# A change to a kernel

A Trainium2 kernel in raw Bass. Each change is traced through the code before it is run; then its result is given, and at the end why.

## The inputs

From the reference program:

~~~python
kernel_name = 'mk_vit_tower_d1_tok_img768_r4_055f72'
~~~

The reference program's inputs, by name, type and shape:

~~~text
x: float32 [64, 12, 224, 224]
L0_tok_channel_weights: float32 [12, 192]
L0_attn_W_qkv: float32 [192, 576]
L0_attn_b_qkv: float32 [576]
L0_ffn_w_fc: float32 [768, 192]
L0_ffn_b_fc: float32 [768]
L0_ffn_w_proj: float32 [192, 768]
L0_ffn_b_proj: float32 [192]
L0_ffn_alpha_e: float32 [3]
L0_ffn_alpha_r: float32 [3]
~~~

## The kernel

This version passes the check below. Parts that the changes do not touch are left out, as marked.

~~~python
from contextlib import ExitStack
import numpy as np
import concourse.bass as bass
from concourse import mybir
F32 = mybir.dt.float32
F32R = mybir.dt.float32r
I32 = mybir.dt.int32
ALU = mybir.AluOpType
ACT = mybir.ActivationFunctionType
AX = mybir.AxisListType
IMAGES, CHANNELS, SIDE = 64, 12, 224
PATCH = 16
GRID = SIDE // PATCH
TOKENS = GRID * GRID
EMBED = 192
HIDDEN = 768
EPS = 1e-5
EMBED_CHOICES = (96, 144, 192)
RATIO_CHOICES = (2, 3, 4)
MIXES = len(EMBED_CHOICES) * len(RATIO_CHOICES)
GROUP = 4
GROUPS = IMAGES // GROUP
Q = 32
HALF = TOKENS // 2
PAIRS = 8
TILES = GROUP * CHANNELS // PAIRS
E2 = EMBED // 2
HT = HIDDEN // 128
PAIR_TOKENS = 2 * TOKENS
ONE_P = CHANNELS
CTX = CHANNELS
ONE_U = 2 * CHANNELS
BASIS = ONE_U + 1
ONE_F = BASIS
COLS = GROUP * CHANNELS
IMAGE_PAIR = 2 * CHANNELS
SEL_AT = 128
MASK_G = SEL_AT + TILES * IMAGE_PAIR
MASK_S, LO_ACT, LO_W = MASK_G + 128, MASK_G + 256, MASK_G + 257
FULL = LO_W + 1
ROW_P, ROW_C, ROW_ONE_U, ROW_ONE_P, ROW_ONE_F, ROW_IN = 0, 128, 256, 384, 512, 640
ROW_OUT = ROW_IN + EMBED
ROW_48 = ROW_OUT + HIDDEN
ROWS = ROW_48 + COLS
PAIR_MASK = TILES * 128
PAIRED = PAIR_MASK + COLS
SLOTS = 12
MAGIC = float(0x5F3759DF)
def constants():
    full = np.zeros((128, FULL), np.float32)
    full[:, :128] = np.eye(128)
# ... lines 52 to 81 left out
def build(nc, x, cw, wqkv, bqkv, wfc, bfc, wproj, bproj, alpha_e, alpha_r, const_full, const_rows, const_paired, out):
    with ExitStack() as ctx:
        def sb(name, shape, dt=F32):
            return ctx.enter_context(nc.sbuf_tensor(name, shape, dt))
        def sem(name):
            return ctx.enter_context(nc.semaphore(name))
# ... lines 88 to 108 left out
        score_mat = sb("score_mat", [128, 128])
# ... lines 110 to 114 left out
        xs = sb("xs", [128, TILES, GRID, SIDE])
        pooled = sb("pooled", [128, TILES, TOKENS])
        p_tok = sb("p_tok", [HALF, 2, GROUP, CHANNELS])
        context_rows = sb("context_rows", [128, TOKENS])
        u_tok = sb("u_tok", [HALF, 2, GROUP, Q])
        phat_tok = sb("phat_tok", [HALF, 2, GROUP, Q])
        uhat_tok = sb("uhat_tok", [HALF, 2, GROUP, 4, Q])
# ... lines 122 to 124 left out
        phat_rows = sb("phat_rows", [128, TOKENS])
        b_rows = sb("b_rows", [128, TOKENS])
        neg_max = sb("neg_max", [HALF, GROUP, 2])
        probs = sb("probs", [HALF, GROUP, 2, TOKENS])
        probs_t = sb("probs_t", [HALF, GROUP, 2, TOKENS])
        three_halves = sb("three_halves", [HALF, 2, 2 * GROUP])
        zero = sb("zero", [128, 1])
        row_inv = sb("row_inv", [HALF, 2, GROUP])
        u_rows = sb("u_rows", [128, TOKENS])
# ... lines 134 to 147 left out
        ps = ctx.enter_context(nc.psum_tensor("ps", [128, 8, 512], F32))
        HB, OB = 4, 6
# ... lines 150 to 161 left out
        setup_pool_self = sem("setup_pool_self")
        reduced = sem("reduced")
        pool_summed = sem("pool_summed")
        p_tok_ready = sem("p_tok_ready")
        stat_steps = sem("stat_steps")
        newton_steps = sem("newton_steps")
        phat_tok_ready = sem("phat_tok_ready")
        phat_turned = sem("phat_turned")
        phat_rows_ready = sem("phat_rows_ready")
        b_summed = sem("b_summed")
        b_rows_ready = sem("b_rows_ready")
# ... lines 173 to 176 left out
        probs_t_ready = sem("probs_t_ready")
        context_summed = sem("context_summed")
        context_rows_ready = sem("context_rows_ready")
        context_ready = sem("context_ready")
        p_in_u_ready = sem("p_in_u_ready")
        row_inv_ready = sem("row_inv_ready")
        u_tok_ready = sem("u_tok_ready")
        u_turned = sem("u_turned")
        u_rows_ready = sem("u_rows_ready")
        g2_summed = sem("g2_summed")
        uhat_tok_ready = sem("uhat_tok_ready")
        uhat_turned = sem("uhat_turned")
        uhat_hi_ready = sem("uhat_hi_ready")
        uhat_ready = sem("uhat_ready")
# ... lines 191 to 202 left out
        block = ctx.enter_context(nc.Block())
        def first(n):
            return isinstance(n, int) and n == 0
        @block.sync
        def _(sp):
            def load(n, t):
                sp.dma_start(xs[:, t], x_tiles[n, :, PAIRS * t:PAIRS * (t + 1)]).then_inc(x_landed[t], 16)
            def reload(n, t):
                sp.wait_ge(reduced, SLOTS * (n - 1) + 2 * t + 2)
                load(n, t)
            def send(m, half):
                sp.wait_ge(out_ready, 8 * m + 4 * half + 4)
                sp.dma_start(out_tiles[2 * m + half],
                             out_sb[0:HALF, half].rearrange("p (b h) e -> p b h e", b=2)).then_inc(out_sent[half], 16)
            def iteration(n, loads=True, sends=True):
                for t in range(TILES):
                    if loads:
                        reload(n + 1, t)
                    if sends and t == 3:
                        send(n - 3, 0)
                if sends:
                    send(n - 3, 1)
            load(0, 0)
            sp.dma_start(cr[:], const_rows).then_inc(cr_landed, 16)
            sp.dma_start(cw_sb[:], cw).then_inc(cw_landed, 16)
            sp.dma_start(cf[:], const_full).then_inc(cf_landed, 16)
            sp.dma_start(paired_sb, const_paired).then_inc(cf_landed, 16)
# ... lines 230 to 237 left out
            sp.dma_start(bproj_sb[:], bproj).then_inc(wproj_landed, 16)
            sp.dma_start(wproj_sb[:], wproj.rearrange("(k p) h -> p k h", k=2)).then_inc(wproj_landed, 16)
            for t in range(3, TILES):
                load(0, t)
            for n in range(3):
                iteration(n, sends=False)
            with sp.Fori(3, GROUPS - 1) as n:
                iteration(n)
            for n in range(GROUPS - 1, GROUPS + 3):
                iteration(n, loads=False)
            for half in range(2):
                sp.wait_ge(out_sent[half], 16 * GROUPS)
        @block.vector
        def _(dve):
# ... lines 252 to 260 left out
            def statistics(n, norm1, norm2):
# ... lines 262 to 265 left out
                    for h in range(2):
                        last = dve.tensor_tensor(prod[:, 0, h, :, 0:CHANNELS], p_tok[:, h], gram[:, h, 1], ALU.mult)
                if norm2:
                    dve.wait_ge(g2_summed, n - 1)
                    gram2 = ps[0:HALF, 1, 0:256].rearrange("p (h b r) -> p h b r", h=2, b=GROUP)
                    for h in range(2):
                        last = dve.tensor_tensor(prod[:, 1, h], u_tok[:, h, :, 0:BASIS], gram2[:, h, :, 0:BASIS],
# ... lines 273 to 289 left out
            def maxima(m):
                for b in range(GROUP):
                    dve.wait_ge(scores_ready, 4 * m + b + 1)
                    dve.tensor_reduce(neg_max[:, b, :],
                                      ps[0:HALF, b, 0:PAIR_TOKENS].rearrange("p (h k) -> p h k", h=2),
                                      AX.X, ALU.max, negate=True).then_inc(max_ready, 1)
            def context(m):
                dve.wait_ge(context_ready, m + 1)
                sums = ps[0:HALF, 2, 0:256].rearrange("p (h b r) -> p h b r", h=2, b=GROUP)
                dve.reciprocal(row_inv[:], sums[:, :, :, ONE_P]).then_inc(row_inv_ready, 1)
                dve.wait_ge(row_inv_ready, m + 1)
                for h in range(2):
                    last = dve.tensor_tensor(u_tok[:, h, :, CTX:ONE_U], sums[:, h, :, 0:CHANNELS],
                                             row_inv[:, h, :].unsqueeze(2).broadcast_to([HALF, GROUP, CHANNELS]),
                                             ALU.mult)
                last.then_inc(u_tok_ready, 1)
            def low_parts(f):
                dve.wait_ge(uhat_hi_ready, f + 1)
                if not first(f):
                    dve.wait_ge(hidden_summed, 12 * f)
                for k in range(2):
                    last = dve.scalar_tensor_tensor(
                        out=uhat_stack[:, PAIR_TOKENS * k:PAIR_TOKENS * (k + 1)],
                        in0=uhat_hi[:, PAIR_TOKENS * k:PAIR_TOKENS * (k + 1)].bitcast(F32),
                        scalar=cf[:, LO_ACT:LO_ACT + 1], in1=ps[:, 2 + k, 0:PAIR_TOKENS],
                        op0=ALU.mult, op1=ALU.add)
                last.then_inc(uhat_ready, 1)
# ... lines 317 to 361 left out
                        out=f_stack[:, 384 * k:384 * (k + 1)], in0=f_hi[:, 384 * k:384 * (k + 1)].bitcast(F32),
                        scalar=cf[:, LO_W:LO_W + 1], in1=ps[:, 4 + k, 0:384], op0=ALU.mult, op1=ALU.add)
                last.then_inc(setup_dve, 1)
            def iteration(n, new=True, attn=True, norm2=True, setup={}):
                for slot in range(SLOTS):
                    if new:
                        reduce_half(n, slot)
                    if slot in setup:
                        setup[slot]()
                    if slot == 1 and (attn or norm2):
                        statistics(n, attn, norm2)
                    if slot == 4 and norm2:
                        low_parts(n - 2)
                    if slot == 5 and attn:
                        maxima(n - 1)
                    if slot == 9 and attn:
                        context(n - 1)
            iteration(0, attn=False, norm2=False,
                      setup={0: setup_a, 2: setup_b, 4: setup_c, 6: setup_d, 8: setup_e})
            iteration(1, norm2=False)
            iteration(2)
            with dve.Fori(3, GROUPS) as n:
                iteration(n)
            iteration(GROUPS, new=False)
            iteration(GROUPS + 1, new=False, attn=False)
        @block.tensor
        def _(pe):
            def mm(o, a, b, start=True, stop=True):
                return pe.matmul(o, a, b, start=start, stop=stop)
# ... lines 391 to 474 left out
                last.then_inc(setup_pe, 1)
            def sum_rows(n, pair):
                first_tile = TILES // 2 * pair
                for t in range(first_tile, first_tile + TILES // 2):
                    pe.wait_ge(reduced, SLOTS * n + 2 * t + 2)
                for h in range(2):
                    o = ps[0:HALF, 0, 2 * COLS * h:2 * COLS * (h + 1)].rearrange("p (g c) -> p g c", g=2)[
                        :, :, IMAGE_PAIR * pair:IMAGE_PAIR * (pair + 1)]
                    for t in range(first_tile, first_tile + TILES // 2):
                        last = mm(o, pooled[:, t, HALF * h:HALF * (h + 1)], sel_gram[:, t], t == first_tile,
                                  t == first_tile + TILES // 2 - 1)
                last.then_inc(pool_summed, 1)
            def turn_phat(m):
                pe.wait_ge(phat_tok_ready, 2 * m + 2)
                for h in range(2):
                    last = pe.transpose(ps[:, 0, HALF * h:HALF * (h + 1)],
                                        phat_tok[:, h].rearrange("p b r -> p (b r)"), ident[0:HALF, 0:HALF])
                last.then_inc(phat_turned, 1)
            def apply_a(m):
                pe.wait_ge(phat_rows_ready, m + 1)
                mm(ps[:, 1, 0:TOKENS], score_mat[:], phat_rows[:]).then_inc(b_summed, 1)
            def scores(m):
                pe.wait_ge(b_rows_ready, m + 1)
                if not first(m):
                    pe.wait_ge(uhat_ready, m)
                for h in range(2):
                    for b in range(GROUP):
                        last = mm(ps[0:HALF, b, TOKENS * h:TOKENS * (h + 1)],
                                  phat_rows[Q * b:Q * (b + 1), HALF * h:HALF * (h + 1)], b_rows[Q * b:Q * (b + 1), :])
                        if h == 1:
                            last.then_inc(scores_ready, 1)
            def turn_probs(m):
                for b in range(GROUP):
                    pe.wait_ge(probs_ready, 4 * m + b + 1)
                    for k in range(2):
                        for h in range(2):
                            at = TOKENS * k + HALF * h
                            last = pe.transpose(ps[0:HALF, b, at:at + HALF],
                                                probs[:, b, h, HALF * k:HALF * (k + 1)], ident[0:HALF, 0:HALF])
                    last.then_inc(probs_turned, 1)
            def weigh(m):
                pe.wait_ge(probs_t_ready, 4 * m + 4)
                for k in range(2):
                    for b in range(GROUP):
                        last = mm(ps[Q * b:Q * (b + 1), 1, 0:TOKENS], phat_tok[:, k, b, :], probs_t[:, b, k, :],
                                  k == 0, k == 1)
                last.then_inc(context_summed, 1)
            def turn_context(m):
                pe.wait_ge(context_rows_ready, m + 1)
                for h in range(2):
                    last = pe.transpose(ps[0:HALF, 2, 128 * h:128 * (h + 1)],
                                        context_rows[:, HALF * h:HALF * (h + 1)], ident)
                last.then_inc(context_ready, 1)
            def turn_u(m):
                pe.wait_ge(u_tok_ready, m + 1)
                pe.wait_ge(p_in_u_ready, m + 1)
                for h in range(2):
                    last = pe.transpose(ps[:, 3, HALF * h:HALF * (h + 1)],
                                        u_tok[:, h].rearrange("p b r -> p (b r)"), ident[0:HALF, 0:HALF])
                last.then_inc(u_turned, 1)
            def apply_g2(m):
                pe.wait_ge(u_rows_ready, m + 1)
                for h in range(2):
                    last = mm(ps[0:HALF, 1, 128 * h:128 * (h + 1)], u_rows[:, HALF * h:HALF * (h + 1)], g2[:])
                last.then_inc(g2_summed, 1)
            def turn_uhat(m):
                pe.wait_ge(uhat_tok_ready, 2 * m + 2)
                for b in range(GROUP):
                    for h in range(2):
                        at = TOKENS * (b % 2) + HALF * h
                        last = pe.transpose(ps[:, 2 + b // 2, at:at + HALF],
                                            uhat_tok[:, h, b].rearrange("p c r -> p (c r)"),
                                            ident[0:HALF, 0:HALF])
                last.then_inc(uhat_turned, 1)
            def hidden(f, unit):
                if unit == 0:
                    pe.wait_ge(uhat_ready, f + 1)
                if not (first(f) and unit < 2):
                    pe.wait_ge(gelu_done, 12 * f + unit - 1)
                half, t = divmod(unit, HT)
                mm(ps[:, HB + unit % 2, 0:PAIR_TOKENS], f_stack[:, 128 * t:128 * (t + 1)],
                   uhat_stack[:, PAIR_TOKENS * half:PAIR_TOKENS * (half + 1)]).then_inc(hidden_summed, 1)
# ... lines 557 to 572 left out
                    last = mm(o, h_lo[:, half, t, at], w1_hi[:, t, :], False, t == HT - 1)
                    if t == HT - 1:
                        last.then_inc(out_summed, 1)
            UNITS2 = {5: (0, 1), 8: (2,), 9: (3, 4), 10: (5, 6), 11: (7, 8)}
            UNITS3 = {0: (9, 10), 1: (11,)}
            def iteration(n, new=True, attn=True, ffn2=True, ffn3=True):
                m = n - 1
                for slot in range(SLOTS):
                    if attn and slot == 0:
                        sum_rows(m, 1)
                    if attn and slot == 4:
                        apply_a(m)
                    if attn and slot == 5:
                        scores(m)
                    if attn and slot == 7:
                        turn_probs(m)
                    if attn and slot == 9:
                        turn_context(m)
                    if attn and slot == 10:
                        turn_u(m)
                    if attn and slot == 11:
                        apply_g2(m)
                    if new and slot == 11:
                        sum_rows(n, 0)
                    if slot < 5 and ffn3:
                        project(n - 3, 0, slot + 1)
                    if 5 <= slot < 11 and ffn3:
                        project(n - 3, 1, slot - 5)
                    if slot == 11 and ffn2:
                        project(n - 2, 0, 0)
                    if ffn2:
                        for unit in UNITS2.get(slot, ()):
                            hidden(n - 2, unit)
                    if ffn3:
                        for unit in UNITS3.get(slot, ()):
                            hidden(n - 3, unit)
                    if attn and slot == 3:
                        turn_phat(m)
                    if ffn2 and slot == 3:
                        turn_uhat(n - 2)
                    if attn and slot == 8:
                        weigh(m)
            setup()
            pe.wait_ge(setup_dve, 14)
            pe.wait_ge(setup_act, ACT_W1)
            pe.wait_ge(setup_pool, 4)
            iteration(0, attn=False, ffn2=False, ffn3=False)
            iteration(1, ffn2=False, ffn3=False)
            iteration(2, ffn3=False)
            with pe.Fori(3, GROUPS) as n:
                iteration(n)
            iteration(GROUPS, new=False)
            iteration(GROUPS + 1, new=False, attn=False)
            iteration(GROUPS + 2, new=False, attn=False, ffn2=False)
        @block.scalar
        def _(act):
            def setup():
# ... lines 630 to 655 left out
            def copy_p_tok(m):
                act.wait_ge(pool_summed, 2 * m + 2)
                if not first(m):
                    act.wait_ge(p_in_u_ready, m)
                sums = ps[0:HALF, 0, 0:4 * COLS].rearrange("p (h g c) -> p h g c", h=2, g=2)
                act.copy(p_tok[:].rearrange("p h b r -> p h (b r)"), sums[:, :, 0, :]).then_inc(p_tok_ready, 1)
            def copy_phat(m):
                act.wait_ge(phat_turned, m + 1)
                act.copy(phat_rows[:], ps[:, 0, 0:TOKENS]).then_inc(phat_rows_ready, 1)
            def copy_b(m):
                act.wait_ge(b_summed, m + 1)
                act.copy(b_rows[:], ps[:, 1, 0:TOKENS]).then_inc(b_rows_ready, 1)
            def exponentials(m):
                for b in range(GROUP):
                    act.wait_ge(max_ready, 4 * m + b + 1)
                    for h in range(2):
                        last = act.activation(probs[:, b, h, :], ps[0:HALF, b, TOKENS * h:TOKENS * (h + 1)], ACT.Exp,
                                              bias=neg_max[:, b, h:h + 1])
                    last.then_inc(probs_ready, 1)
# ... lines 675 to 679 left out
            def copy_context(m):
                act.wait_ge(context_summed, m + 1)
                act.copy(context_rows[:], ps[:, 1, 0:TOKENS]).then_inc(context_rows_ready, 1)
            def copy_u(m):
                act.wait_ge(u_turned, m + 1)
                if not first(m):
                    act.wait_ge(u_kept_ready[0], m)
                act.copy(u_rows[:], ps[:, 3, 0:TOKENS]).then_inc(u_rows_ready, 1)
            def copy_uhat(m):
                act.wait_ge(uhat_turned, m + 1)
                act.copy(uhat_hi[:].rearrange("p (k c) -> p k c", k=2),
                         ps[:, 2:4, 0:PAIR_TOKENS]).then_inc(uhat_hi_ready, 1)
            def gelu(f, unit):
                half, t = divmod(unit, HT)
                act.wait_ge(hidden_summed, 12 * f + unit + 1)
                if not (first(f) and unit < 4):
                    act.wait_ge(h_lo_ready, 12 * f + unit - 3)
                if t == 0 and not first(f):
                    act.wait_ge(out_summed, 8 * f - 4 + 4 * half)
                summed = ps[:, HB + unit % 2, 0:PAIR_TOKENS]
                act.activation(h_f32[:, unit % 4, :], summed, ACT.Gelu_apprx_tanh)
                act.activation(h_hi[:, half, t, :], summed, ACT.Gelu_apprx_tanh).then_inc(gelu_done, 1)
            def take_out(f, half, tile):
                act.wait_ge(out_summed, 8 * f + 4 * half + tile + 1)
                if tile == 0 and not first(f):
                    act.wait_ge(out_sent[half], 16 * f)
                act.copy(out_sb[0:HALF, half, tile, :], ps[0:HALF, OB + tile % 2, 0:EMBED]).then_inc(out_ready, 1)
            UNITS2 = {5: (0,), 8: (1,), 9: (2, 3), 10: (4, 5), 11: (6, 7)}
            UNITS3 = {0: (8, 9), 1: (10,), 2: (11,)}
            TAKES = {1: (0, 0), 2: (0, 1), 4: (0, 2), 5: (0, 3), 7: (1, 0), 8: (1, 1), 10: (1, 2), 11: (1, 3)}
            ATTENTION = {1: [copy_p_tok], 4: [copy_phat], 6: [exponentials], 7: [copy_probs], 9: [copy_context],
                         10: [copy_u]}
            def iteration(n, attn=True, ffn2=True, ffn3=True):
                m = n - 1
                for slot in range(SLOTS):
                    if attn:
                        for step in ATTENTION.get(slot, ()):
                            step(m)
                    if ffn2 and slot == 4:
                        copy_uhat(n - 2)
                    if attn and slot == 4:
                        copy_b(m)
                    if ffn3 and slot in TAKES:
                        take_out(n - 3, *TAKES[slot])
                    if ffn2:
                        for unit in UNITS2.get(slot, ()):
                            gelu(n - 2, unit)
                    if ffn3:
                        for unit in UNITS3.get(slot, ()):
                            gelu(n - 3, unit)
            setup()
            iteration(1, ffn2=False, ffn3=False)
            iteration(2, ffn3=False)
            with act.Fori(3, GROUPS) as n:
                iteration(n)
            iteration(GROUPS)
            iteration(GROUPS + 1, attn=False)
            iteration(GROUPS + 2, attn=False, ffn2=False)
        @block.gpsimd
        def _(pool):
            def setup():
                pool.memset(stat[:], 1.0).then_inc(setup_pool_self, 1)
                pool.memset(phat_tok[:], 0.0).then_inc(setup_pool_self, 1)
                pool.memset(u_tok[:], 0.0).then_inc(setup_pool_self, 1)
                pool.memset(uhat_tok[:], 0.0).then_inc(setup_pool_self, 1)
                pool.wait_ge(setup_pool_self, 4)
                pool.memset(phat_tok[:, :, :, ONE_P:ONE_P + 1], 1.0).then_inc(setup_pool_self, 1)
                pool.memset(u_tok[:, :, :, ONE_U:ONE_U + 1], 1.0).then_inc(setup_pool_self, 1)
                pool.memset(uhat_tok[:, :, :, :, ONE_F:ONE_F + 1].rearrange("p h b c r -> p (h b) c r"), 1.0).then_inc(setup_pool_self, 1)
                pool.wait_ge(setup_act, ACT_W0T)
                pool.tensor_tensor(w0t, w0t, coef, ALU.mult).then_inc(setup_pool, 1)
# ... lines 751 to 754 left out
                pool.memset(zero[:], 0.0).then_inc(setup_pool_self, 1)
                pool.memset(three_halves[:], 1.5).then_inc(setup_pool, 1)
                pool.wait_ge(setup_pool, 4)
                pool.wait_ge(setup_pool_self, 8)
            inv_std = stat[:, 2].rearrange("p k (h b) -> p k h b", h=2)
            def inverse_roots(n):
                at = 12 * (n - 1)
                pool.wait_ge(stat_steps, 4 * n)
                h, y = stat[:, 3], stat[:, 2]
                for step in range(3):
# ... lines 765 to 769 left out
                    pool.wait_ge(newton_steps, at + 4 * step + 3)
                    pool.tensor_tensor(y, y, newton[:], ALU.mult).then_inc(newton_steps, 1)
                    pool.wait_ge(newton_steps, at + 4 * step + 4)
            def scale_p():
                for h in range(2):
                    pool.tensor_tensor(phat_tok[:, h, :, 0:CHANNELS], p_tok[:, h],
                                       inv_std[:, 0, h, :].unsqueeze(2).broadcast_to([HALF, GROUP, CHANNELS]),
                                       ALU.mult).then_inc(phat_tok_ready, 1)
# ... lines 778 to 784 left out
            def low_part(f, unit):
                half, t = divmod(unit, HT)
                pool.wait_ge(gelu_done, 12 * f + unit + 1)
                pool.tensor_tensor(h_lo[:, half, t, :], h_f32[:, unit % 4, :], h_hi[:, half, t, :].bitcast(F32),
                                   ALU.subtract).then_inc(h_lo_ready, 1)
            def p_into_u(m):
                if not first(m):
                    pool.wait_ge(uhat_tok_ready, 2 * m)
                pool.tensor_tensor(u_tok[:, :, :, 0:CHANNELS].rearrange("p h b r -> p (h b) r"),
                                   p_tok[:].rearrange("p h b r -> p (h b) r"),
                                   zero[0:HALF, :].unsqueeze(2).broadcast_to([HALF, 2 * GROUP, CHANNELS]),
                                   ALU.add).then_inc(p_in_u_ready, 1)
            def keep_u(f, half):
                if half == 0:
                    pool.wait_ge(u_rows_ready, f + 1)
                else:
                    pool.wait_ge(u_kept_ready[0], f + 1)
                if not first(f):
                    pool.wait_ge(out_summed, 8 * f - 4 + 4 * half)
                    if half == 0:
                        pool.wait_ge(u_kept_ready[1], f)
                pool.tensor_tensor(u_kept[half][:], (u_rows, u_kept[0])[half][:],
                                   zero[:].broadcast_to([128, TOKENS]), ALU.add).then_inc(u_kept_ready[half], 1)
            def iteration(n, attn=True, ffn2=True, ffn3=True):
                if ffn3:
                    low_part(n - 3, 8)
                    keep_u(n - 3, 1)
                    low_part(n - 3, 9)
                if attn or ffn2:
                    inverse_roots(n)
                if attn:
                    scale_p()
                if ffn2:
                    scale_u()
                if ffn3:
                    low_part(n - 3, 10)
                    low_part(n - 3, 11)
                if attn:
                    p_into_u(n - 1)
                if ffn2:
                    keep_u(n - 2, 0)
                    for unit in range(8):
                        low_part(n - 2, unit)
            setup()
            iteration(1, ffn2=False, ffn3=False)
            iteration(2, ffn3=False)
            with pool.Fori(3, GROUPS) as n:
                iteration(n)
            iteration(GROUPS)
            iteration(GROUPS + 1, attn=False)
            iteration(GROUPS + 2, attn=False, ffn2=False)
def kernel(x, L0_tok_channel_weights, L0_attn_W_qkv, L0_attn_b_qkv, L0_ffn_w_fc, L0_ffn_b_fc, L0_ffn_w_proj,
           L0_ffn_b_proj, L0_ffn_alpha_e, L0_ffn_alpha_r):
    import concourse.bacc as bacc
    from concourse.bass_utils import run_bass_kernel_spmd
    full, rows, paired = constants()
    arrays = {
# ... lines 842 to 845 left out
        "alpha_r": np.tile(L0_ffn_alpha_r, len(EMBED_CHOICES)).reshape(-1, 1),
# ... lines 847 to 850 left out
    args = [nc.dram_tensor(k, v.shape, F32, kind="ExternalInput").ap() for k, v in arrays.items()]
    out = nc.dram_tensor("out", (IMAGES, TOKENS, EMBED), F32, kind="ExternalOutput").ap()
# ... lines 853 to 856 left out
~~~

## The check

Each version is built for the chip and then run in the instruction-level simulator with its race detector on. The run must end, and the outputs must be finite and agree with the reference within bounds. A version can fail by a data race, a semaphore race, a deadlock, NaN or inf, wrong values, a read of memory that it has not written, or a refusal by the build. The simulator fills memory that was never written with NaN and refuses most reads of bytes that still belong to an earlier tile.

## Change 1, to the kernel above

~~~diff
--- before.py
+++ after.py
@@ -45,6 +45,7 @@
 PAIR_MASK = TILES * 128
 PAIRED = PAIR_MASK + COLS
 SLOTS = 12
+LAG = 5
 MAGIC = float(0x5F3759DF)
 def constants():
     full = np.zeros((128, FULL), np.float32)
@@ -115,6 +116,8 @@
         xs = sb("xs", [128, TILES, GRID, SIDE])
         pooled = sb("pooled", [128, TILES, TOKENS])
         p_tok = sb("p_tok", [HALF, 2, GROUP, CHANNELS])
+        p_kept = sb("p_kept", [HALF, 2, GROUP, CHANNELS])
+        phat_kept = sb("phat_kept", [HALF, 2, GROUP, Q])
         context_rows = sb("context_rows", [128, TOKENS])
         u_tok = sb("u_tok", [HALF, 2, GROUP, Q])
         phat_tok = sb("phat_tok", [HALF, 2, GROUP, Q])
@@ -179,6 +182,8 @@
         context_rows_ready = sem("context_rows_ready")
         context_ready = sem("context_ready")
         p_in_u_ready = sem("p_in_u_ready")
+        p_kept_ready = sem("p_kept_ready")
+        phat_kept_ready = sem("phat_kept_ready")
         row_inv_ready = sem("row_inv_ready")
         u_tok_ready = sem("u_tok_ready")
         u_turned = sem("u_turned")
@@ -203,6 +208,13 @@
         block = ctx.enter_context(nc.Block())
         def first(n):
             return isinstance(n, int) and n == 0
+        def run(engine, iteration, start=0):
+            for n in range(start, GROUPS + LAG):
+                if n == LAG:
+                    with engine.Fori(LAG, GROUPS) as i:
+                        iteration(i, set(range(LAG + 1)))
+                elif n < LAG or n >= GROUPS:
+                    iteration(n, {k for k in range(LAG + 1) if 0 <= n - k < GROUPS})
         @block.sync
         def _(sp):
             def load(n, t):
@@ -214,14 +226,14 @@
                 sp.wait_ge(out_ready, 8 * m + 4 * half + 4)
                 sp.dma_start(out_tiles[2 * m + half],
                              out_sb[0:HALF, half].rearrange("p (b h) e -> p b h e", b=2)).then_inc(out_sent[half], 16)
-            def iteration(n, loads=True, sends=True):
+            def iteration(n, on, loads=True):
                 for t in range(TILES):
                     if loads:
                         reload(n + 1, t)
-                    if sends and t == 3:
-                        send(n - 3, 0)
-                if sends:
-                    send(n - 3, 1)
+                    if t == 1 and 5 in on:
+                        send(n - 5, 1)
+                    if t == 4 and 4 in on:
+                        send(n - 4, 0)
             load(0, 0)
             sp.dma_start(cr[:], const_rows).then_inc(cr_landed, 16)
             sp.dma_start(cw_sb[:], cw).then_inc(cw_landed, 16)
@@ -239,12 +251,12 @@
             sp.dma_start(wproj_sb[:], wproj.rearrange("(k p) h -> p k h", k=2)).then_inc(wproj_landed, 16)
             for t in range(3, TILES):
                 load(0, t)
-            for n in range(3):
-                iteration(n, sends=False)
-            with sp.Fori(3, GROUPS - 1) as n:
-                iteration(n)
-            for n in range(GROUPS - 1, GROUPS + 3):
-                iteration(n, loads=False)
+            for n in range(LAG):
+                iteration(n, set(range(n + 1)))
+            with sp.Fori(LAG, GROUPS - 1) as n:
+                iteration(n, set(range(LAG + 1)))
+            for n in range(GROUPS - 1, GROUPS + LAG):
+                iteration(n, {k for k in range(LAG + 1) if n - k < GROUPS}, loads=False)
             for half in range(2):
                 sp.wait_ge(out_sent[half], 16 * GROUPS)
         @block.vector
@@ -266,7 +278,7 @@
                     for h in range(2):
                         last = dve.tensor_tensor(prod[:, 0, h, :, 0:CHANNELS], p_tok[:, h], gram[:, h, 1], ALU.mult)
                 if norm2:
-                    dve.wait_ge(g2_summed, n - 1)
+                    dve.wait_ge(g2_summed, n - 2)
                     gram2 = ps[0:HALF, 1, 0:256].rearrange("p (h b r) -> p h b r", h=2, b=GROUP)
                     for h in range(2):
                         last = dve.tensor_tensor(prod[:, 1, h], u_tok[:, h, :, 0:BASIS], gram2[:, h, :, 0:BASIS],
@@ -362,28 +374,22 @@
                         out=f_stack[:, 384 * k:384 * (k + 1)], in0=f_hi[:, 384 * k:384 * (k + 1)].bitcast(F32),
                         scalar=cf[:, LO_W:LO_W + 1], in1=ps[:, 4 + k, 0:384], op0=ALU.mult, op1=ALU.add)
                 last.then_inc(setup_dve, 1)
-            def iteration(n, new=True, attn=True, norm2=True, setup={}):
+            SETUP = {0: setup_a, 2: setup_b, 4: setup_c, 6: setup_d, 8: setup_e}
+            def iteration(n, on):
                 for slot in range(SLOTS):
-                    if new:
+                    if 0 in on:
                         reduce_half(n, slot)
-                    if slot in setup:
-                        setup[slot]()
-                    if slot == 1 and (attn or norm2):
-                        statistics(n, attn, norm2)
-                    if slot == 4 and norm2:
-                        low_parts(n - 2)
-                    if slot == 5 and attn:
-                        maxima(n - 1)
-                    if slot == 9 and attn:
-                        context(n - 1)
-            iteration(0, attn=False, norm2=False,
-                      setup={0: setup_a, 2: setup_b, 4: setup_c, 6: setup_d, 8: setup_e})
-            iteration(1, norm2=False)
-            iteration(2)
-            with dve.Fori(3, GROUPS) as n:
-                iteration(n)
-            iteration(GROUPS, new=False)
-            iteration(GROUPS + 1, new=False, attn=False)
+                    if first(n) and slot in SETUP:
+                        SETUP[slot]()
+                    if slot == 2 and (1 in on or 3 in on):
+                        statistics(n, 1 in on, 3 in on)
+                    if slot == 4 and 2 in on:
+                        maxima(n - 2)
+                    if slot == 9 and 3 in on:
+                        low_parts(n - 3)
+                    if slot == 11 and 2 in on:
+                        context(n - 2)
+            run(dve, iteration)
         @block.tensor
         def _(pe):
             def mm(o, a, b, start=True, stop=True):
@@ -475,6 +481,8 @@
                 last.then_inc(setup_pe, 1)
             def sum_rows(n, pair):
                 first_tile = TILES // 2 * pair
+                if pair == 0 and not first(n):
+                    pe.wait_ge(b_rows_ready, n)
                 for t in range(first_tile, first_tile + TILES // 2):
                     pe.wait_ge(reduced, SLOTS * n + 2 * t + 2)
                 for h in range(2):
@@ -492,11 +500,10 @@
                 last.then_inc(phat_turned, 1)
             def apply_a(m):
                 pe.wait_ge(phat_rows_ready, m + 1)
-                mm(ps[:, 1, 0:TOKENS], score_mat[:], phat_rows[:]).then_inc(b_summed, 1)
+                mm(ps[:, 0, 0:TOKENS], score_mat[:], phat_rows[:]).then_inc(b_summed, 1)
             def scores(m):
                 pe.wait_ge(b_rows_ready, m + 1)
-                if not first(m):
-                    pe.wait_ge(uhat_ready, m)
+                pe.wait_ge(stat_steps, 4 * (m + 1) + 1)
                 for h in range(2):
                     for b in range(GROUP):
                         last = mm(ps[0:HALF, b, TOKENS * h:TOKENS * (h + 1)],
@@ -513,10 +520,10 @@
                                                 probs[:, b, h, HALF * k:HALF * (k + 1)], ident[0:HALF, 0:HALF])
                     last.then_inc(probs_turned, 1)
             def weigh(m):
-                pe.wait_ge(probs_t_ready, 4 * m + 4)
+                pe.wait_ge(phat_kept_ready, m + 1)
                 for k in range(2):
                     for b in range(GROUP):
-                        last = mm(ps[Q * b:Q * (b + 1), 1, 0:TOKENS], phat_tok[:, k, b, :], probs_t[:, b, k, :],
+                        last = mm(ps[Q * b:Q * (b + 1), 1, 0:TOKENS], phat_kept[:, k, b, :], probs_t[:, b, k, :],
                                   k == 0, k == 1)
                 last.then_inc(context_summed, 1)
             def turn_context(m):
@@ -529,7 +536,7 @@
                 pe.wait_ge(u_tok_ready, m + 1)
                 pe.wait_ge(p_in_u_ready, m + 1)
                 for h in range(2):
-                    last = pe.transpose(ps[:, 3, HALF * h:HALF * (h + 1)],
+                    last = pe.transpose(ps[:, 2, HALF * h:HALF * (h + 1)],
                                         u_tok[:, h].rearrange("p b r -> p (b r)"), ident[0:HALF, 0:HALF])
                 last.then_inc(u_turned, 1)
             def apply_g2(m):
@@ -573,57 +580,53 @@
                     last = mm(o, h_lo[:, half, t, at], w1_hi[:, t, :], False, t == HT - 1)
                     if t == HT - 1:
                         last.then_inc(out_summed, 1)
-            UNITS2 = {5: (0, 1), 8: (2,), 9: (3, 4), 10: (5, 6), 11: (7, 8)}
-            UNITS3 = {0: (9, 10), 1: (11,)}
-            def iteration(n, new=True, attn=True, ffn2=True, ffn3=True):
-                m = n - 1
+            UNITS4 = {0: (2, 3), 1: (4, 5), 2: (6, 7), 3: (8, 9), 4: (10,), 7: (11,)}
+            UNITS3 = {11: (0, 1)}
+            PARTS5 = {0: [(1, 2)], 1: [(1, 3)], 2: [(1, 4), (1, 5)]}
+            PARTS4 = {4: [(0, 0)], 5: [(0, 1)], 6: [(0, 2), (0, 3)], 7: [(0, 4)], 8: [(0, 5)], 10: [(1, 0)],
+                      11: [(1, 1)]}
+            def iteration(n, on):
                 for slot in range(SLOTS):
-                    if attn and slot == 0:
-                        sum_rows(m, 1)
-                    if attn and slot == 4:
-                        apply_a(m)
-                    if attn and slot == 5:
-                        scores(m)
-                    if attn and slot == 7:
-                        turn_probs(m)
-                    if attn and slot == 9:
-                        turn_context(m)
-                    if attn and slot == 10:
-                        turn_u(m)
-                    if attn and slot == 11:
-                        apply_g2(m)
-                    if new and slot == 11:
+                    if slot == 0 and 1 in on:
+                        sum_rows(n - 1, 1)
+                    if slot == 0 and 3 in on:
+                        turn_u(n - 3)
+                    if slot == 1 and 3 in on:
+                        apply_g2(n - 3)
+                    if slot == 3 and 2 in on:
+                        scores(n - 2)
+                    if slot == 7 and 2 in on:
+                        turn_probs(n - 2)
+                    if slot == 9 and 2 in on:
+                        pe.wait_ge(probs_t_ready, 4 * (n - 2) + 4)
+                    if slot == 9 and 1 in on:
+                        turn_phat(n - 1)
+                    if slot == 9 and 3 in on:
+                        turn_uhat(n - 3)
+                    if slot == 9 and 2 in on:
+                        weigh(n - 2)
+                    if slot == 10 and 1 in on:
+                        apply_a(n - 1)
+                    if slot == 10 and 2 in on:
+                        turn_context(n - 2)
+                    if 5 in on:
+                        for half, part in PARTS5.get(slot, ()):
+                            project(n - 5, half, part)
+                    if 4 in on:
+                        for half, part in PARTS4.get(slot, ()):
+                            project(n - 4, half, part)
+                        for unit in UNITS4.get(slot, ()):
+                            hidden(n - 4, unit)
+                    if slot == 11 and 0 in on:
                         sum_rows(n, 0)
-                    if slot < 5 and ffn3:
-                        project(n - 3, 0, slot + 1)
-                    if 5 <= slot < 11 and ffn3:
-                        project(n - 3, 1, slot - 5)
-                    if slot == 11 and ffn2:
-                        project(n - 2, 0, 0)
-                    if ffn2:
-                        for unit in UNITS2.get(slot, ()):
-                            hidden(n - 2, unit)
-                    if ffn3:
+                    if 3 in on:
                         for unit in UNITS3.get(slot, ()):
                             hidden(n - 3, unit)
-                    if attn and slot == 3:
-                        turn_phat(m)
-                    if ffn2 and slot == 3:
-                        turn_uhat(n - 2)
-                    if attn and slot == 8:
-                        weigh(m)
             setup()
             pe.wait_ge(setup_dve, 14)
             pe.wait_ge(setup_act, ACT_W1)
             pe.wait_ge(setup_pool, 4)
-            iteration(0, attn=False, ffn2=False, ffn3=False)
-            iteration(1, ffn2=False, ffn3=False)
-            iteration(2, ffn3=False)
-            with pe.Fori(3, GROUPS) as n:
-                iteration(n)
-            iteration(GROUPS, new=False)
-            iteration(GROUPS + 1, new=False, attn=False)
-            iteration(GROUPS + 2, new=False, attn=False, ffn2=False)
+            run(pe, iteration)
         @block.scalar
         def _(act):
             def setup():
@@ -656,7 +659,7 @@
             def copy_p_tok(m):
                 act.wait_ge(pool_summed, 2 * m + 2)
                 if not first(m):
-                    act.wait_ge(p_in_u_ready, m)
+                    act.wait_ge(p_kept_ready, m)
                 sums = ps[0:HALF, 0, 0:4 * COLS].rearrange("p (h g c) -> p h g c", h=2, g=2)
                 act.copy(p_tok[:].rearrange("p h b r -> p h (b r)"), sums[:, :, 0, :]).then_inc(p_tok_ready, 1)
             def copy_phat(m):
@@ -664,9 +667,9 @@
                 act.copy(phat_rows[:], ps[:, 0, 0:TOKENS]).then_inc(phat_rows_ready, 1)
             def copy_b(m):
                 act.wait_ge(b_summed, m + 1)
-                act.copy(b_rows[:], ps[:, 1, 0:TOKENS]).then_inc(b_rows_ready, 1)
-            def exponentials(m):
-                for b in range(GROUP):
+                act.copy(b_rows[:], ps[:, 0, 0:TOKENS]).then_inc(b_rows_ready, 1)
+            def exponentials(m, images):
+                for b in images:
                     act.wait_ge(max_ready, 4 * m + b + 1)
                     for h in range(2):
                         last = act.activation(probs[:, b, h, :], ps[0:HALF, b, TOKENS * h:TOKENS * (h + 1)], ACT.Exp,
@@ -684,7 +687,7 @@
                 act.wait_ge(u_turned, m + 1)
                 if not first(m):
                     act.wait_ge(u_kept_ready[0], m)
-                act.copy(u_rows[:], ps[:, 3, 0:TOKENS]).then_inc(u_rows_ready, 1)
+                act.copy(u_rows[:], ps[:, 2, 0:TOKENS]).then_inc(u_rows_ready, 1)
             def copy_uhat(m):
                 act.wait_ge(uhat_turned, m + 1)
                 act.copy(uhat_hi[:].rearrange("p (k c) -> p k c", k=2),
@@ -704,46 +707,51 @@
                 if tile == 0 and not first(f):
                     act.wait_ge(out_sent[half], 16 * f)
                 act.copy(out_sb[0:HALF, half, tile, :], ps[0:HALF, OB + tile % 2, 0:EMBED]).then_inc(out_ready, 1)
-            UNITS2 = {5: (0,), 8: (1,), 9: (2, 3), 10: (4, 5), 11: (6, 7)}
-            UNITS3 = {0: (8, 9), 1: (10,), 2: (11,)}
-            TAKES = {1: (0, 0), 2: (0, 1), 4: (0, 2), 5: (0, 3), 7: (1, 0), 8: (1, 1), 10: (1, 2), 11: (1, 3)}
-            ATTENTION = {1: [copy_p_tok], 4: [copy_phat], 6: [exponentials], 7: [copy_probs], 9: [copy_context],
-                         10: [copy_u]}
-            def iteration(n, attn=True, ffn2=True, ffn3=True):
-                m = n - 1
+            UNITS4 = {0: (0, 1), 1: (2, 3), 2: (4, 5), 3: (6, 7), 4: (8, 9), 7: (10,), 8: (11,)}
+            TAKES5 = {0: [(1, 0)], 1: [(1, 1)], 3: [(1, 2), (1, 3)]}
+            TAKES4 = {6: [(0, 0)], 7: [(0, 1)], 8: [(0, 2)], 9: [(0, 3)]}
+            def iteration(n, on):
                 for slot in range(SLOTS):
-                    if attn:
-                        for step in ATTENTION.get(slot, ()):
-                            step(m)
-                    if ffn2 and slot == 4:
-                        copy_uhat(n - 2)
-                    if attn and slot == 4:
-                        copy_b(m)
-                    if ffn3 and slot in TAKES:
-                        take_out(n - 3, *TAKES[slot])
-                    if ffn2:
-                        for unit in UNITS2.get(slot, ()):
-                            gelu(n - 2, unit)
-                    if ffn3:
-                        for unit in UNITS3.get(slot, ()):
-                            gelu(n - 3, unit)
+                    if 5 in on:
+                        for half, tile in TAKES5.get(slot, ()):
+                            take_out(n - 5, half, tile)
+                    if slot == 1 and 1 in on:
+                        copy_p_tok(n - 1)
+                    if slot == 5 and 2 in on:
+                        exponentials(n - 2, (0, 1))
+                    if 4 in on:
+                        for half, tile in TAKES4.get(slot, ()):
+                            take_out(n - 4, half, tile)
+                    if slot == 6 and 2 in on:
+                        exponentials(n - 2, (2, 3))
+                    if slot == 8 and 2 in on:
+                        copy_probs(n - 2)
+                    if 4 in on:
+                        for unit in UNITS4.get(slot, ()):
+                            gelu(n - 4, unit)
+                    if slot == 0 and 3 in on:
+                        copy_u(n - 3)
+                    if slot == 9 and 1 in on:
+                        copy_phat(n - 1)
+                    if slot == 9 and 3 in on:
+                        copy_uhat(n - 3)
+                    if slot == 10 and 2 in on:
+                        copy_context(n - 2)
+                    if slot == 10 and 1 in on:
+                        copy_b(n - 1)
             setup()
-            iteration(1, ffn2=False, ffn3=False)
-            iteration(2, ffn3=False)
-            with act.Fori(3, GROUPS) as n:
-                iteration(n)
-            iteration(GROUPS)
-            iteration(GROUPS + 1, attn=False)
-            iteration(GROUPS + 2, attn=False, ffn2=False)
+            run(act, iteration, 1)
         @block.gpsimd
         def _(pool):
             def setup():
                 pool.memset(stat[:], 1.0).then_inc(setup_pool_self, 1)
                 pool.memset(phat_tok[:], 0.0).then_inc(setup_pool_self, 1)
+                pool.memset(phat_kept[:], 0.0).then_inc(setup_pool_self, 1)
                 pool.memset(u_tok[:], 0.0).then_inc(setup_pool_self, 1)
                 pool.memset(uhat_tok[:], 0.0).then_inc(setup_pool_self, 1)
-                pool.wait_ge(setup_pool_self, 4)
+                pool.wait_ge(setup_pool_self, 5)
                 pool.memset(phat_tok[:, :, :, ONE_P:ONE_P + 1], 1.0).then_inc(setup_pool_self, 1)
+                pool.memset(phat_kept[:, :, :, ONE_P:ONE_P + 1], 1.0).then_inc(setup_pool_self, 1)
                 pool.memset(u_tok[:, :, :, ONE_U:ONE_U + 1], 1.0).then_inc(setup_pool_self, 1)
                 pool.memset(uhat_tok[:, :, :, :, ONE_F:ONE_F + 1].rearrange("p h b c r -> p (h b) c r"), 1.0).then_inc(setup_pool_self, 1)
                 pool.wait_ge(setup_act, ACT_W0T)
@@ -755,7 +763,7 @@
                 pool.memset(zero[:], 0.0).then_inc(setup_pool_self, 1)
                 pool.memset(three_halves[:], 1.5).then_inc(setup_pool, 1)
                 pool.wait_ge(setup_pool, 4)
-                pool.wait_ge(setup_pool_self, 8)
+                pool.wait_ge(setup_pool_self, 10)
             inv_std = stat[:, 2].rearrange("p k (h b) -> p k h b", h=2)
             def inverse_roots(n):
                 at = 12 * (n - 1)
@@ -770,7 +778,9 @@
                     pool.wait_ge(newton_steps, at + 4 * step + 3)
                     pool.tensor_tensor(y, y, newton[:], ALU.mult).then_inc(newton_steps, 1)
                     pool.wait_ge(newton_steps, at + 4 * step + 4)
-            def scale_p():
+            def scale_p(m):
+                if not first(m):
+                    pool.wait_ge(phat_kept_ready, m)
                 for h in range(2):
                     pool.tensor_tensor(phat_tok[:, h, :, 0:CHANNELS], p_tok[:, h],
                                        inv_std[:, 0, h, :].unsqueeze(2).broadcast_to([HALF, GROUP, CHANNELS]),
@@ -787,13 +797,25 @@
                 pool.wait_ge(gelu_done, 12 * f + unit + 1)
                 pool.tensor_tensor(h_lo[:, half, t, :], h_f32[:, unit % 4, :], h_hi[:, half, t, :].bitcast(F32),
                                    ALU.subtract).then_inc(h_lo_ready, 1)
+            def p_columns(a):
+                return a[:, :, :, 0:CHANNELS].rearrange("p h b r -> p (h b) r")
+            zeros = zero[0:HALF, :].unsqueeze(2).broadcast_to([HALF, 2 * GROUP, CHANNELS])
             def p_into_u(m):
+                pool.wait_ge(p_kept_ready, m + 1)
                 if not first(m):
                     pool.wait_ge(uhat_tok_ready, 2 * m)
-                pool.tensor_tensor(u_tok[:, :, :, 0:CHANNELS].rearrange("p h b r -> p (h b) r"),
-                                   p_tok[:].rearrange("p h b r -> p (h b) r"),
-                                   zero[0:HALF, :].unsqueeze(2).broadcast_to([HALF, 2 * GROUP, CHANNELS]),
-                                   ALU.add).then_inc(p_in_u_ready, 1)
+                pool.tensor_tensor(p_columns(u_tok), p_columns(p_kept), zeros, ALU.add).then_inc(p_in_u_ready, 1)
+            def keep_p(m):
+                pool.wait_ge(p_tok_ready, m + 1)
+                if not first(m):
+                    pool.wait_ge(p_in_u_ready, m)
+                pool.tensor_tensor(p_columns(p_kept), p_columns(p_tok), zeros, ALU.add).then_inc(p_kept_ready, 1)
+            def keep_phat(m):
+                pool.wait_ge(phat_tok_ready, 2 * m + 2)
+                if not first(m):
+                    pool.wait_ge(context_summed, m)
+                pool.tensor_tensor(p_columns(phat_kept), p_columns(phat_tok), zeros,
+                                   ALU.add).then_inc(phat_kept_ready, 1)
             def keep_u(f, half):
                 if half == 0:
                     pool.wait_ge(u_rows_ready, f + 1)
@@ -805,34 +827,33 @@
                         pool.wait_ge(u_kept_ready[1], f)
                 pool.tensor_tensor(u_kept[half][:], (u_rows, u_kept[0])[half][:],
                                    zero[:].broadcast_to([128, TOKENS]), ALU.add).then_inc(u_kept_ready[half], 1)
-            def iteration(n, attn=True, ffn2=True, ffn3=True):
-                if ffn3:
-                    low_part(n - 3, 8)
-                    keep_u(n - 3, 1)
-                    low_part(n - 3, 9)
-                if attn or ffn2:
+            def iteration(n, on):
+                if 4 in on:
+                    for unit in range(HT):
+                        low_part(n - 4, unit)
+                if 1 in on or 3 in on:
                     inverse_roots(n)
-                if attn:
-                    scale_p()
-                if ffn2:
+                if 1 in on:
+                    scale_p(n - 1)
+                if 3 in on:
                     scale_u()
-                if ffn3:
-                    low_part(n - 3, 10)
-                    low_part(n - 3, 11)
-                if attn:
-                    p_into_u(n - 1)
-                if ffn2:
-                    keep_u(n - 2, 0)
-                    for unit in range(8):
-                        low_part(n - 2, unit)
+                if 4 in on:
+                    for unit in range(HT, 10):
+                        low_part(n - 4, unit)
+                    keep_u(n - 4, 1)
+                if 2 in on:
+                    p_into_u(n - 2)
+                if 1 in on:
+                    keep_p(n - 1)
+                if 4 in on:
+                    for unit in range(10, 12):
+                        low_part(n - 4, unit)
+                if 3 in on:
+                    keep_u(n - 3, 0)
+                if 1 in on:
+                    keep_phat(n - 1)
             setup()
-            iteration(1, ffn2=False, ffn3=False)
-            iteration(2, ffn3=False)
-            with pool.Fori(3, GROUPS) as n:
-                iteration(n)
-            iteration(GROUPS)
-            iteration(GROUPS + 1, attn=False)
-            iteration(GROUPS + 2, attn=False, ffn2=False)
+            run(pool, iteration, 1)
 def kernel(x, L0_tok_channel_weights, L0_attn_W_qkv, L0_attn_b_qkv, L0_ffn_w_fc, L0_ffn_b_fc, L0_ffn_w_proj,
            L0_ffn_b_proj, L0_ffn_alpha_e, L0_ffn_alpha_r):
     import concourse.bacc as bacc
~~~

### Trace

1. The diff, hunk by hunk.
- `LAG = 5`; new SBUF tensors `p_kept` and `phat_kept`; semaphores `p_kept_ready` and `phat_kept_ready`; a `run` driver with stage sets `on`.
- SP: half 1 of image group n-5 is sent at t=1, half 0 of n-4 at t=4.
- DVE: statistics at slot 2 (`g2_summed` wait now n-2), maxima(n-2) at slot 4, low_parts(n-3) at slot 9, context(n-2) at slot 11.
- PE: sum_rows gains a `b_rows_ready` wait. apply_a moves from bank 1 to bank 0, and turn_u from bank 3 to bank 2. scores drops `uhat_ready` for `stat_steps`. weigh reads `phat_kept` and waits on `phat_kept_ready`, and the `probs_t_ready` wait moves into the schedule. New slot tables.
- ACT: copy_p_tok waits on `p_kept_ready`; copy_b reads bank 0, copy_u bank 2; exponentials are split in pairs; new slot order.
- Pool: memsets of `phat_kept`, with setup counts 5 and 10; scale_p gains a wait; keep_p and keep_phat are new; the order is new.

2. Driver, with GROUPS = 16. `run` does n = 0..4 statically, Fori(5, 16), then 16..20. Stage k is on when 0 <= n-k < 16. SP does 0..4, Fori(5, 15), then 15..20. At n=5 the register f = n-5 is 0, so `first(f)` is False. In take_out(0,1,0) that yields `out_sent[1] >= 0`, which is met at once. Stage 4 holds f>=1 inside the Fori. The counts agree.

3. Pool setup. The self increments are five printed memsets, four ones-memsets and `zero`, making ten, and the old count was eight by the same sum. `phat_kept` is zeroed, its ones column set, and columns 0:12 are written by keep_phat before weigh reads them. The new Pool operands are all in SBUF, which suits an engine barred from PSUM.

4. Do `stat_steps` still count by n? statistics runs for n = 1..18 (1 or 3 on), and inverse_roots waits 4*n over the same range. scores(n-2) waits 4(n-1)+1 = 4n-3. For n=2 that is 5, the first step of statistics(2). The exact carrier of the increments in statistics is left out; the printed use agrees with four per trip.

5. Banks 0..3 before scores(n-2) at slot 3. The gram read and bank 1's gram2 belong to statistics(n). gram2 follows `g2_summed >= n-2`, reached by apply_g2(n-3), which itself waited on `u_rows_ready`, so copy_u has left bank 2. The reads of banks 2 and 3 by low_parts(n-4) lie earlier in DVE's FIFO than statistics(n). The dropped `uhat_ready` wait is thus replaced as far as scores is concerned.

6. Bank 0 later in the trip. The `probs_t_ready >= 4(n-2)+4` wait precedes turn_phat. apply_a waits `phat_rows_ready >= n`, after copy_phat's read. sum_rows(n,0) waits `b_rows_ready >= n`, given by copy_b(n-1) at slot 10. At n=1 turn_phat waits `phat_tok_ready >= 2`, behind statistics. Bank 0 is ordered.

7. Bank 1: apply_g2(n-3) follows turn_context(n-3), which waited for copy_context. weigh(n-2) comes after the probs wait, and maxima and the exponentials are behind that. Ordered.

8. Bank 2 at slots 9 and 10, taken at n=3, the first trip with both stages 2 and 3. PE issues turn_uhat(0), writing banks 2 and 3 columns 0:392; then weigh(1) into bank 1, apply_a(2) into bank 0, and turn_context(1): `pe.transpose(ps[0:HALF, 2, 128 * h:128 * (h + 1)]`, bank 2 columns 0:256. The readers of turn_uhat's result are ACT's copy_uhat(0) and DVE's low_parts(0), whose `in1=ps[:, 2 + k, 0:PAIR_TOKENS]` reads all 128 partitions of bank 2. Is low_parts(0) finished before turn_context(1) writes?

9. Every wait on PE after turn_uhat(0) and before turn_context(1):
- `phat_kept_ready >= 2` comes from Pool's keep_phat(1), made in trip 2.
- `phat_rows_ready >= 3` comes from copy_phat(2), issued on ACT before copy_uhat(0).
- `context_rows_ready >= 2` comes from copy_context(1), on ACT after copy_uhat(0). It needs only `context_summed >= 2`, from weigh(1).
That closes the ACT read. It brings nothing from DVE: copy_uhat gives `uhat_hi_ready`, which starts low_parts, but nobody upstream of turn_context waits for `uhat_ready`.

10. Could something else bring it? The only PE wait on `uhat_ready` left is hidden(0,0) at slot 11, behind turn_context. project(n-4,0,5) sits at slot 8, before turn_uhat; project(n-4,1,0) comes later in slot 10 than turn_context. The unseen lines of project therefore do not lie in the gap. sum_rows(3,0), which waits on `reduced`, is also at slot 11. In the old order turn_uhat was at slot 3, and scores at slot 5 waited `uhat_ready >= m`, ahead of turn_context at slot 9. That removed wait had also covered this pair.

11. Timing: DVE reaches low_parts only after reduce_half(n, 9), a large reduction whose x tile must also have landed. ACT and PE can run copy_uhat, copy_context and turn_context meanwhile. The pair is unordered in a middle trip such as n=10 (low_parts(7), turn_context(8)) and up to n=17 as well. The overlap covers the same bytes, and the Trainium skill's PSUM page makes a TensorE write beside a VectorE read of one bank and quadrant a collision too. If the write lands first, the low part of uhat is computed from context sums.

12. Remaining buffers. p_tok: copy_p_tok(m) waits `p_kept_ready >= m`; keep_p follows scale_p on Pool. p_kept: keep_p(n-1) waits `p_in_u_ready >= n-1`, from p_into_u(n-2) just before it. phat_tok: scale_p waits for keep_phat, and turn_phat(n-2) precedes the pool_summed that feeds statistics(n). phat_kept: keep_phat waits `context_summed >= n-1`, from weigh(n-2).

13. Deadlock. gelu(n-4,9) needs six low_parts, exactly those placed before inverse_roots. low_parts(n-3) needs hidden(n-4,11) at PE slot 7. keep_u(n-3,0) needs `out_summed >= 8(n-4)+4`, expected from project slot 8, whose body is partly left out. hidden(n-3,1) needs gelu(n-4,11), at ACT slot 8. No cycle shows.

14. Weighing: the counts and the kept copies hold and no hang appears. The one fault found is the unordered pair on PSUM bank 2, low_parts(n-3) on DVE against turn_context(n-2) on PE, first at n=3. The race detector should name it before any value comparison, so the forecast is a data race.

Verdict before the run: it fails with a data race (chance of passing: 5 in 100).

### Result

The version failed with a data race.

~~~text
PsumBankConflict: PSUM bank conflict (core 0): PE WRITE(ps) and the earlier DVE READ(ps) both use PSUM bank 2, partitions 0-31, and nothing orders them: the earlier instruction is DVE instruction #98 and engine PE is only synchronized with DVE instructions through #92.
Prior Instruction I-425 : DVE TensorScalarPtr wait:S[uhat_hi_ready]>=1 out=[dt.float32r@uhat_stack_set:[[784, 128], [1, 392]]] in=[dt.float32@uhat_hi_set:[[784, 128], [1, 392]], dt.float32@cf_set+528:[[530, 128], [1, 1]], dt.float32@ps_set+1024:[[4096, 128], [1, 392]]] op0=AluOpType.mult reverse0=False op1=AluOpType.add reverse1=False apply_transpose=False is_tensor_scalar_addr=False is_scalar_tensor_tensor=True is_tensor_tensor_scan=False negate_second_output=False 
Current Instruction I-927 :  PE Matmult wait:S[context_rows_ready]>=2 out=[dt.float32@ps_set+1024:[[4096, 98], [1, 128]]] in=[dt.float32@cf_set:[[530, 128], [1, 128]], dt.float32@context_rows_set:[[196, 128], [1, 98]]] start_tensor_calc=True stop_tensor_calc=True is_transpose=True tile_size=(128, 128) tile_position=(0, 0) 
~~~

## Trying a fix

Steps 8 to 11 found it: the prior DVE read with `uhat_hi_ready` >= 1 is low_parts(0), and the PE write after `context_rows_ready` >= 2 is turn_context(1), on bank 2. A repair can hold turn_context(m) for low_parts(m - 1), that is `uhat_ready` >= m.

~~~diff
--- before.py
+++ after.py
@@ -529,4 +529,6 @@
             def turn_context(m):
                 pe.wait_ge(context_rows_ready, m + 1)
+                if not first(m):
+                    pe.wait_ge(uhat_ready, m)
                 for h in range(2):
                     last = pe.transpose(ps[0:HALF, 2, 128 * h:128 * (h + 1)],
~~~

The increment of `uhat_ready` follows both bank reads, so count m closes the pair in every trip. The new risk is a deadlock, but low_parts(n-3) needs only copy_uhat(n-3), from turn_uhat at PE slot 9, and hidden(n-4, 11) at slot 7, both ahead of turn_context. Bank 3 is next written by scores, behind `stat_steps`. What remains is a fault in left-out lines of statistics or project that the first one hid. Chance of passing: 87 in 100.

The patched version passed the check.

The patched version passed in the simulator and was not run on a chip. The patch cures the fault. It gives up the overlap of `low_parts(n - 3)` with `turn_context(n - 2)` and the `project` behind it; issuing that `project` first, untested, would spare it. "needs only" is false: DVE's order also puts `maxima(n - 2)` and `reduce_half(n, 9)` first. "next written by scores" fails at n = 17, where `turn_uhat(15)`, behind `hidden(14, 0)`, is next.

## Why change 1 failed

The deciding rule is on the Trainium skill's PSUM page: two engines on one bank and quadrant must be ordered. Before the change, `pe.wait_ge(uhat_ready, m)` in `scores` stood between `turn_uhat` and `turn_context` and protected both bank reads of `low_parts`. The wait on ACT's copy carries nothing about `low_parts(n - 3)` on DVE. On a chip, a collision could follow, or `low_parts` could read context data. Not run.

The trace in hindsight. The forecast was right. Steps 8 to 10 decided it and named the reported pair, the trip n = 3 and the dropped wait. Step 11's "large reduction" rested on the unprinted `reduce_half`, and steps 4, 10 and 13 touched the partly unseen `statistics` and `project`; the finding needs no left-out line, because it rests on missing order and not on timing. The patched version supports steps 12 and 13 in the simulator: the kept copies and the schedule hold, with one wait added in `turn_context`.

To carry over. When a software pipeline is rescheduled and a wait is removed, list every later access on that engine which the wait also covered, and for each reused PSUM bank check every other engine that accesses it, since a semaphore from ACT may carry nothing about DVE.
